# A change to a kernel

A Trainium2 kernel in raw Bass. Each change is traced through the code before it is run; then its result is given, and at the end why.

## The inputs

From the reference program:

~~~python
kernel_name = 'mk_perceiver_d1_seqx_r2_2d3ca2'
~~~

The reference program's inputs, by name, type and shape:

~~~text
x: float32 [64, 64, 512]
ctx_1024: float32 [64, 512, 512]
mask_1x1xSxS2_bk1: bool [1, 1, 64, 512]
L0_xattn_W_Q: float32 [512, 512]
L0_xattn_W_K: float32 [512, 512]
L0_xattn_W_V: float32 [512, 512]
L0_xattn_W_O: float32 [512, 512]
L0_attn_Wq: float32 [512, 512]
L0_attn_bq: float32 [512]
L0_attn_Wk: float32 [512, 512]
L0_attn_bk: float32 [512]
L0_attn_Wv: float32 [512, 512]
L0_attn_bv: float32 [512]
L0_attn_Wo: float32 [512, 512]
L0_attn_bo: float32 [512]
L0_ffn_W1: float32 [2048, 512]
L0_ffn_b1: float32 [2048]
L0_ffn_W2: float32 [512, 2048]
L0_ffn_b2: float32 [512]
~~~

## The kernel

This version passes the check below. Parts that the changes do not touch are left out, as marked.

~~~python
from collections import namedtuple
from contextlib import ExitStack
import concourse.bass as bass
import concourse.mybir as mybir
F32 = mybir.dt.float32
F32R = mybir.dt.float32r
I32 = mybir.dt.int32
U8 = mybir.dt.uint8
ALU = mybir.AluOpType
ACT = mybir.ActivationFunctionType
AXIS = mybir.AxisListType
P = 128
BATCHES, SEQ, D, KEYS = 64, 64, 512, 512
HEADS = 16
DK = D // HEADS
DC = D // P
PAIRS = HEADS // 2
TOKENS = BATCHES * SEQ
FF = 4 * D
FC = FF // P
# ... lines 21 to 25 left out
Unit = namedtuple("Unit", "half off")
def later(u, n):
    return Unit(u.half, u.off + n)
def parity(u):
    return u.off % 2
def number(u):
    return u.half * 2 + u.off
def is_unit(u, n):
    return isinstance(u.half, int) and number(u) == n
def total(u, per_unit, k=0):
    return u.half * (2 * per_unit) + (per_unit * u.off + k)
def total_of_parity(u, per_unit, k=0):
    return u.half * per_unit + (per_unit * (u.off // 2) + k)
def wait(eng, sem, value):
    if not (isinstance(value, int) and value <= 0):
        eng.wait_ge(sem, value)
class Banks:
    def __init__(self, prologue, full, last_but_one, last):
        self.prologue = prologue
        self.uses = {"full": full, "last_but_one": last_but_one, "last": last}
        self.first, self.per = len(prologue), len(full)
    def before(self, u, name=None, kind="full"):
# ... lines 48 to 52 left out
    def at(self, u, name, kind="full"):
        j = self.before(u, name, kind)
        earlier = (j + 1 - j % 2) // 2
        return j % 2, earlier if u is None else u.half * self.per + earlier
    def drained(self, bank, units=0):
# ... lines 58 to 69 left out
def build(nc, x, x_t, ctx, mask, w_cross, w_self, bq, bk, bv, bo, w1, b1, w2, b2,
# ... lines 71 to 74 left out
    with outer:
        def sem(name):
            return outer.enter_context(nc.semaphore(name))
        def sems(name):
            return [sem(f"{name}_{i}") for i in range(2)]
        def sb(stack, name, shape, dt=F32):
            return stack.enter_context(nc.sbuf_tensor(name, shape, dt))
        PJ = [outer.enter_context(nc.psum_tensor(f"project_{i}", [P, 512], F32)) for i in range(2)]
        S = outer.enter_context(nc.psum_tensor("scores", [P, 1024], F32))
        PT = outer.enter_context(nc.psum_tensor("probs_t_psum", [P, 1024], F32))
        PV = outer.enter_context(nc.psum_tensor("attended_t", [P, 2, 512], F32))
        YB = [S[:, 0:512], S[:, 512:1024], PT[:, 0:512], PT[:, 512:1024]]
        XB = [PV[:, 0, :], PV[:, 1, :]]
# ... lines 88 to 99 left out
        thresh = sb(outer, "thresholds", [P, 2, 2])
# ... lines 101 to 111 left out
        b1_sb = sb(outer, "b1_sb", [P, FC])
# ... lines 113 to 141 left out
        with ExitStack() as st:
            w_raw = sb(st, "ff_w_raw", [P, 2, FC, 512])
        f_weights = ExitStack()
        outer.enter_context(f_weights)
        w1_q = sb(f_weights, "w1_ternary", [P, DC, FF], F32R)
        w2_q = sb(f_weights, "w2_ternary", [P, FC, D], F32R)
        with ExitStack() as st:
            sw_hi = sb(st, "self_w_hi", [P, 4, DC, D], F32R)
            with ExitStack() as raw:
                sw_raw = sb(raw, "self_w_raw", [P, 4, DC, D])
            sw_lo = sb(st, "self_w_lo", [P, 4, DC, D], F32R)
            sq_t = sb(st, "self_q_t", [P, 2, DC, 4, SEQ])
            sk_t = sb(st, "self_k_t", [P, 2, DC, 4, SEQ])
            sres = sb(st, "self_residual", [P, 2, 2, D])
            sv = sb(st, "self_v", [P, 2, 2, D])
            sx = sb(st, "self_x", [P, 2, 2, D])
            sxn = sb(st, "self_x_norm", [P, 2, D])
            bv_sb = sb(st, "bv_sb", [P, D])
            bo_sb = sb(st, "bo_sb", [P, D])
            sxt_hi = sb(st, "self_xt_hi", [P, DC, 4 * SEQ], F32R)
            sxt_lo = sb(st, "self_xt_lo", [P, DC, 4 * SEQ], F32R)
            s_p = sb(st, "self_probs", [P, 1024])
            s_pt = sb(st, "self_probs_t", [P, 1024])
            sat_hi = sb(st, "self_at_hi", [P, DC, P], F32R)
            sat_lo = sb(st, "self_at_lo", [P, DC, P], F32R)
            f_scratch = sb(st, "ff_weight_scratch", [P, 512])
# ... lines 168 to 182 stand in the diff
        mask_in = sem("mask_in")
        mask_step = sem("mask_step")
        mask_counted = sem("mask_counted")
        flag_ready = sem("flag_ready")
        w_in = [sem(f"w_in_{n}") for n in range(4)]
        w_hi_ready = sem("w_hi_ready")
        w_lo_ready = sem("w_lo_ready")
        wq_sum = sem("wq_sum")
        wq_centred = sem("wq_centred")
        class Phase:
            def __init__(self, name):
                s = lambda n: sem(f"{name}_{n}")
# ... lines 195 to 223 left out
        ctx_hi_ready = sem("ctx_hi_ready")
        ctx_lo_ready = sem("ctx_lo_ready")
        G = Phase("self")
        self_bias_in = sem("self_bias_in")
        sw_in = [sem(f"sw_in_{n}") for n in range(4)]
        sw_hi_ready = [sem(f"sw_hi_ready_{n}") for n in range(4)]
        sw_lo_ready = [sem(f"sw_lo_ready_{n}") for n in range(4)]
        ff_bias_in = sem("ff_bias_in")
        fw_in = sems("fw_in")
        fw_summed = sem("fw_summed")
        fw_abs = sem("fw_abs")
        fw_total = sem("fw_total")
        fw_thresh = sem("fw_thresh")
        fw_neg = sem("fw_neg")
        fw_ready = sem("fw_ready")
        fx_in = sems("fx_in")
        f_stats, f_agg, f_eps, f_rstd, f_xn, f_res = (
            sem("f_stats"), sem("f_agg"), sem("f_eps"), sem("f_rstd"), sem("f_xn"), sem("f_res"))
        xb_full, xb_free, fxt_hi_ready = sem("xb_full"), sem("xb_free"), sem("fxt_hi_ready")
# ... lines 243 to 248 stand in the diff
        def split_products(e, out_ap, pairs, before_last=None, half_way=None):
            n = 0
            last = None
            for s_hi, s_lo, m_hi, m_lo in pairs:
# ... lines 253 to 315 left out
        S_UNITS, NT = TOKENS // (4 * SEQ), 2
# ... lines 317 to 344 left out
        SLOT = [(pair % 2) * 4 + pair // 2 for pair in range(PAIRS)]
# ... lines 346 to 350 left out
        def self_qk_products(e, bank, n, w, before_last=None):
            for i in range(2):
                cols = slice((2 * n + i) * P, (2 * n + i + 1) * P)
# ... lines 354 to 357 left out
        def self_v_products(e, bank, t, before_last=None):
            rows = slice(t * P, t * P + P)
# ... lines 360 to 362 left out
        def self_score_products(half, t):
            for c in range(DC):
                for b in range(2):
                    for r in range(4):
                        rows, at = slice(DK * r, DK * r + DK), SEQ * (r % 2)
# ... lines 368 to 380 left out
        def self_qk_copy(bank, half, name):
            n = int(name[1])
            dst, bias = (sq_t, bq_sb) if name[0] == "Q" else (sk_t, bk_sb)
            for i in range(2):
                last = nc.scalar.activation(
                    dst[:, half, 2 * n + i, :, :].rearrange("p b s -> p (b s)"),
                    PJ[bank][:, 256 * i:256 * i + 256], ACT.Identity,
                    bias=bias[:, 2 * n + i:2 * n + i + 1])
# ... lines 389 to 506 left out
            def v_proj(u, v, j, half_way=None):
                bank = begin(u, f"V{j}")
                split_products(e, PJ[bank][:], [
                    (ctx_hi[:, parity(v), j, c, :], ctx_lo[:, parity(v), j, c, :],
                     cw_hi[:, 2, c, :], cw_lo[:, 2, c, :])
                    for c in range(DC)], half_way=half_way).then_inc(C.pj_full[bank], 1)
# ... lines 513 to 558 left out
            def o_products(bank):
                return split_products(e, PJ[bank][0:K.tp, :], [
                    (cat_hi[:, c, 0:K.tp], cat_lo[:, c, 0:K.tp], cw_hi[:, 3, c, :], cw_lo[:, 3, c, :])
                    for c in range(DC)])
            def o_proj(u, t, kind):
                bank = begin(u, f"O{t}", kind)
                wait(e, C.at_lo, total(u, K.nt, t + 1))
                o_products(bank).then_inc(C.pj_full[bank], 1)
# ... lines 567 to 678 left out
            def full(u, name, kind="full"):
                bank, before = K.banks.at(u, name, kind)
                wait(e, C.pj_full[bank], before + 1)
                return bank
            def keys_out(u, v, m):
                bank = full(u, f"K{m}")
                nc.scalar.activation(ck_t[parity(v)][:, m, :, :].rearrange("p j k -> p (j k)"),
                                     PJ[bank][:], ACT.Copy).then_inc(C.pj_free[bank], 1)
# ... lines 687 to 690 left out
            def a_hi(u, t):
                wait(e, C.pv_done, total(u, 4, 4 // K.nt * (t + 1)))
                nc.scalar.activation(cat_hi[:, :, 0:K.tp], K.attended_t(t), ACT.Copy) \
                    .then_inc(C.at_hi, 1)
# ... lines 695 to 715 left out
            def probs_t_out(u, q):
                wait(e, C.pt_full, total(u, 4, q + 1))
                wait(e, C.pv_done, total(u, 4, q))
                nc.scalar.activation(c_pt[:], PT[:], ACT.Copy).then_inc(C.pt_ready, 1)
# ... lines 720 to 790 left out
        def cross_dve(e, K):
            def full(u, name, kind="full"):
                bank, before = K.banks.at(u, name, kind)
                wait(e, C.pj_full[bank], before + 1)
                return bank
# ... lines 796 to 809 left out
            def a_lo(u, t):
                wait(e, C.at_hi, total(u, K.nt, t + 1))
                nc.vector.tensor_tensor(cat_lo[:, :, 0:K.tp], K.attended_t(t),
                                        cat_hi[:, :, 0:K.tp].bitcast(F32),
                                        ALU.subtract).then_inc(C.at_lo, 1)
            def values_out(u, v, j):
                bank = full(u, f"V{j}")
                nc.vector.tensor_copy(cv[:, parity(v), j, :], PJ[bank][:]) \
                    .then_inc(C.pj_free[bank], 1)
# ... lines 819 to 836 left out
            def divide(u, q):
                divide_by_sums(e, C, lambda k: total(u, 4, q + k), groups,
                               c_row_sum[:, q % 2, 0:groups], c_row_scale[:, q % 2, 0:groups],
                               c_p[q % 2])
            def residual(u, t, kind="full"):
                bank = full(u, f"O{t}", kind)
                nc.vector.tensor_tensor(cx[parity(u)][0:K.tp, t, :], PJ[bank][0:K.tp, :],
                                        cx[parity(u)][0:K.tp, t, :], ALU.add) \
                    .then_inc(C.pj_free[bank], 1)
# ... lines 846 to 850 left out
            def step(u, kind):
                more, ahead = kind != "last", kind == "full"
# ... lines 853 to 896 left out
            def last_step(u):
# ... lines 898 to 930 left out
            first = Unit(0, 0)
# ... lines 932 to 947 left out
        def rstd_of(e, agg, eps, done, v, per, rows):
# ... lines 949 to 955 left out
        def cross_pool(e, K):
            def logit_scales(v):
# ... lines 958 to 965 left out
                for dst in range(2):
                    for src in range(2):
                        k = src if K.nt == 2 else 0
                        rows = slice(SEQ * k, SEQ * k + SEQ)
# ... lines 970 to 973 left out
            def step(u, kind):
                if kind != "last":
                    logit_scales(later(u, 1))
                if kind == "last_but_one":
                    rstd_of(e, G.agg, G.eps, G.rstd, S_FIRST, NT, P)
                if kind == "last":
                    self_w_lo(e, 2)
                    rstd_of(e, G.agg, G.eps, G.rstd, S_SECOND, NT, P)
                    e.wait_ge(self_bias_in, 80)
                    self_residuals(e, S_FIRST)
            logit_scales(Unit(0, 0))
            run_steps(e, K.units, step)
        F_UNITS, FT, LEAD = TOKENS // (4 * P), 4, 2
# ... lines 987 to 994 stand in the diff
                nc.vector.bn_stats(stats[:, t, :], fx[:, parity(v), t, :]).then_inc(f_stats, 1)
        def ff_ln_aggregate(e):
            for t in range(FT):
                nc.vector.bn_aggr(mean_var[:, t, :], stats[:, t, :]).then_inc(f_agg, 1)
        def ff_ln_normalise(e, v, t):
            wait(e, f_rstd, total(v, FT, t + 1))
            wait(e, xb_full, total(v, FT, t - 1))
# ... lines 1002 to 1030 stand in the diff
        def self_sync(e):
# ... lines 1032 to 1055 stand in the diff
            run_steps(e, S_UNITS, step)
            for i in range(2):
                e.wait_ge(G.stored[i], 16 * NT * S_UNITS // 2)
        def self_pe(e):
            def begin(u, name, kind="full"):
                bank, before = SB.at(u, name, kind)
                wait(e, G.pj_free[bank], before)
                return bank
            def x_transpose(u, v, t):
                bank = begin(u, f"X{t}")
                wait(e, G.xn, total(v, NT, t + 1))
                self_x_transposes(bank, t).then_inc(G.pj_full[bank], 1)
            def qk_proj(u, name, w, kind="full", before_last=None):
                bank = begin(u, name, kind)
                self_qk_products(e, bank, int(name[1]), w, before_last).then_inc(G.pj_full[bank], 1)
            def v_proj(u, t, kind="full", before_last=None):
                bank = begin(u, f"V{t}", kind)
                self_v_products(e, bank, t, before_last).then_inc(G.pj_full[bank], 1)
            def scores(u, t):
                wait(e, G.s_shifted, total(u, NT, t))
                self_score_products(parity(u), t).then_inc(G.s_full, 1)
# ... lines 1077 to 1083 left out
            def attend_waits(u, t):
                wait(e, G.at_lo, total(u, NT, t - 1))
                wait(e, G.pt_ready, total(u, NT, t + 1))
            def attend(u, t):
                for head in range(HEADS):
                    rows = slice(DK * (head % 4), DK * (head % 4) + DK)
                    for b in range(2):
                        keys = slice(SEQ * b, SEQ * b + SEQ)
                        col = (t * DC + head // 4) * SEQ
                        at = SLOT[head // 2] * P + SEQ * (head % 2)
                        last = nc.tensor.matmul(
                            PV[rows, b, col:col + SEQ],
# ... lines 1096 to 1138 stand in the diff
                if is_unit(u, 1):
                    e.wait_ge(fw_abs, 1)
# ... lines 1141 to 1151 stand in the diff
                bank, before = SB.at(u, name, kind)
                wait(e, G.pj_full[bank], before + 1)
                return bank
            def x_hi(u, v, t):
                bank = full(u, f"X{t}")
                self_x_hi(bank, t).then_inc(G.xt_hi, 1)
            def a_hi(u, kind):
                full(u, "O0", kind)
                wait(e, G.pv_done, total(u, NT, NT))
                nc.scalar.activation(by_batch(sat_hi), s_attended_t(1), ACT.Copy) \
                    .then_inc(G.at_hi, 1)
            def qk_out(u, v, name, kind="full"):
                bank = full(u, name, kind)
                self_qk_copy(bank, parity(v), name).then_inc(G.pj_free[bank], 1)
            def exponentials(u, t):
                wait(e, G.s_shifted, total(u, NT, t + 1))
                nc.scalar.activation(s_p[:], s_d[:], ACT.Exp, scale=SCORE_SCALE) \
                    .then_inc(G.p_ready, 1)
            def probs_t_out(u, t):
                wait(e, G.pt_full, total(u, NT, t + 1))
                wait(e, G.pv_done, total(u, NT, t))
                nc.scalar.activation(s_pt[:], PT[:], ACT.Copy).then_inc(G.pt_ready, 1)
            def magnitudes(u, first, last):
                if not (is_unit(u, 0) or is_unit(u, 1)):
                    return
                w = u.off
                if first == 0:
                    e.wait_ge(fw_in[w], 16)
                for n in range(first, last):
# ... lines 1181 to 1198 stand in the diff
                magnitudes(u, 9, 12)
                probs_t_out(u, 1)
                magnitudes(u, 12, 16)
                if kind == "full":
                    x_hi(u, later(u, 2), 0)
# ... lines 1204 to 1212 stand in the diff
                bank, before = SB.at(u, name, kind)
                wait(e, G.pj_full[bank], before + 1)
                return bank
            def x_lo(u, v, t):
                bank = full(u, f"X{t}")
                wait(e, G.xt_hi, total(v, NT, t + 1))
                self_x_lo(bank, t).then_inc(G.pj_free[bank], 1)
            def a_hi(u):
                wait(e, G.pv_done, total(u, NT, 1))
                nc.vector.tensor_copy(by_batch(sat_hi), s_attended_t(0)).then_inc(G.at_hi, 1)
            def a_lo(u, t):
                wait(e, G.at_hi, total(u, NT, t + 1))
                nc.vector.tensor_tensor(by_batch(sat_lo), s_attended_t(t),
                                        by_batch(sat_hi).bitcast(F32), ALU.subtract) \
                    .then_inc(G.at_lo, 1)
# ... lines 1228 to 1235 stand in the diff
                wait(e, G.s_full, total(u, NT, t + 1))
                nc.vector.reduce_max(row_max[:], rows(S), AXIS.X).then_inc(G.s_max, 1)
                wait(e, G.s_max, total(u, NT, t + 1))
                nc.vector.tensor_tensor(rows(s_d), rows(S),
                                        row_max[:].unsqueeze(2).to_broadcast([P, HEADS, SEQ]),
                                        ALU.subtract).then_inc(G.s_shifted, 1)
            def divide(u, t):
                wait(e, G.p_ready, total(u, NT, t + 1))
                nc.vector.reduce_sum(row_sum[:], s_p[:].rearrange("p (g k) -> p g k", g=HEADS), AXIS.X) \
# ... lines 1245 to 1248 left out
            def residual(u, t, kind):
                bank = full(u, f"O{t}", kind)
                if t == 0:
                    wait(e, G.res, total(u, NT, NT))
# ... lines 1253 to 1312 stand in the diff
                    e.wait_ge(fw_total, 1)
                    nc.vector.tensor_scalar(thresh[:, 0, :], W_SUMS, 0.5 / (D * FF),
                                            0.5 * QUANT_EPS, ALU.mult, ALU.add) \
                        .then_inc(fw_thresh, 1)
                    e.wait_ge(fw_thresh, 1)
# ... lines 1318 to 1328 stand in the diff
                if kind != "last":
                    self_residuals(e, later(u, 1))
                if kind == "full":
# ... lines 1332 to 1337 stand in the diff
                if kind == "full":
                    w = later(u, 2)
                    wait(e, f_xn, total(u, FT, FT))
                    wait(e, f_res, total(u, FT, FT))
                    for t in range(FT):
                        e.dma_start(fx[:, parity(w), t, :], f_x2[number(w), t]) \
                            .then_inc(fx_in[parity(w)], 16)
                for t in range(FT):
                    wait(e, y_new[t], total(u, 1, 1))
                    e.dma_start(f_out[number(u), t], fres[:, parity(u), t, :]) \
                        .then_inc(f_stored[parity(u)], 16)
            run_steps(e, F_UNITS, step)
# ... lines 1350 to 1376 stand in the diff
                    elif t == FT - 1:
                        last.then_inc(y_m, 1)
            def step(u, kind):
                v, more = later(u, 1), kind != "last"
                for m in range(FC):
                    if m + LEAD < FC:
                        hidden(u, m + LEAD)
                    elif more:
# ... lines 1385 to 1438 stand in the diff
                        if m == 1:
                            ff_ln_aggregate(e)
# ... lines 1441 to 1447 stand in the diff
                        wait(e, f_res, total(u, FT, FT))
# ... lines 1449 to 1459 stand in the diff
                wait(e, fx_in[parity(v)], total_of_parity(v, 16 * FT, 16 * FT))
                wait(e, f_stored[parity(v)], total_of_parity(v, 16 * FT))
                for t in range(FT):
                    e.tensor_tensor(fres[:, parity(v), t, :], fx[:, parity(v), t, :], b2_sb[:],
                                    ALU.add).then_inc(f_res, 1)
            def step(u, kind):
# ... lines 1466 to 1472 stand in the diff
        def choose(e, program):
            e.wait_ge(flag_ready, 1)
            only_last = e.value_load(flag_i[0:1, 0:1], min_val=0, max_val=1)
            with e.If(only_last):
# ... lines 1477 to 1482 left out
        def _(e):
            m = mask.rearrange("a b s k -> (a b s) k")
            for half in range(2):
                e.dma_start(mask_u8[SEQ * half:SEQ * half + SEQ, :], m).then_inc(mask_in, 16)
# ... lines 1487 to 1585 left out
~~~

## The check

Each version is built for the chip and then run in the instruction-level simulator with its race detector on. The run must end, and the outputs must be finite and agree with the reference within bounds. A version can fail by a data race, a semaphore race, a deadlock, NaN or inf, wrong values, a read of memory that it has not written, or a refusal by the build. The simulator fills memory that was never written with NaN and refuses most reads of bytes that still belong to an earlier tile.

## Change 1, to the kernel above

~~~diff
--- before.py
+++ after.py
@@ -168,15 +168,22 @@
             s_d = sb(st, "self_scores_shifted", [P, 1024])
         with ExitStack() as st:
             fx = sb(st, "ff_x", [P, 2, 4, D])
-            fxn = sb(st, "ff_x_norm", [P, 2, D])
-            b2_sb = sb(st, "b2_sb", [P, D])
-            sb(st, "ff_gap", [P, D])
-            h_hi = sb(st, "hidden_hi", [P, 4, 512], F32R)
+            fxt_1 = sb(st, "ff_xt_1", [P, 2, DC, 4 * P], F32R)
             fxt_0 = sb(st, "ff_xt_0", [P, 2, DC, 4 * P], F32R)
             fres = sb(st, "ff_residual", [P, 2, 4, D])
-            h_lo = sb(st, "hidden_lo", [P, 4, 512], F32R)
+            h_hi_a = sb(st, "hidden_hi_a", [P, 2, 512], F32R)
+            sb(st, "ff_gap_0", [P, 1024])
+            h_lo_a = sb(st, "hidden_lo_a", [P, 2, 512], F32R)
+            sb(st, "ff_gap_1", [P, 3072])
+            h_hi_b = sb(st, "hidden_hi_b", [P, 2, 512], F32R)
+            sb(st, "ff_gap_2", [P, 1024])
             h_raw = sb(st, "hidden", [P, 2, 512])
-            fxt_1 = sb(st, "ff_xt_1", [P, 2, DC, 4 * P], F32R)
+            h_lo_b = sb(st, "hidden_lo_b", [P, 2, 512], F32R)
+            fxn = sb(st, "ff_x_norm", [P, 2, D])
+            sb(st, "ff_gap_3", [P, D])
+            b2_sb = sb(st, "b2_sb", [P, D])
+            h_hi = [t[:, i, :] for t in (h_hi_a, h_hi_b) for i in range(2)]
+            h_lo = [t[:, i, :] for t in (h_lo_a, h_lo_b) for i in range(2)]
             fxt_hi = [t[:, 0] for t in (fxt_0, fxt_1)]
             fxt_lo = [t[:, 1] for t in (fxt_0, fxt_1)]
         const_ready = sem("const_ready")
@@ -243,6 +250,7 @@
         h_full, h_relu, h_hi_ready, h_lo_ready = (
             sem("h_full"), sem("h_relu"), sem("h_hi_ready"), sem("h_lo_ready"))
         y_m = sem("y_m")
+        last_o_full, last_o_free = sem("last_o_full"), sem("last_o_free")
         y_full = [sem(f"y_full_{t}") for t in range(4)]
         y_new = [sem(f"y_new_{t}") for t in range(4)]
         f_stored = sems("f_stored")
@@ -987,8 +995,21 @@
         f_x2 = x2.rearrange("(u t p) d -> u t p d", t=FT, p=P)
         f_out = out.rearrange("(u t p) d -> u t p d", t=FT, p=P)
         W_SUMS = PV[:, 0, 0:2]
-        flat_q = [t[:].rearrange("p a b -> p (a b)").rearrange("p (k n) -> p k n", n=512)
-                  for t in (w1_q, w2_q)]
+        by_row_tile = [
+            (w_raw[:, 0].rearrange("p k n -> p (k n)").rearrange("p (c m n) -> p m c n", c=DC, n=P),
+             w1_q[:].rearrange("p c (m n) -> p m c n", n=P)),
+            (w_raw[:, 1].rearrange("p m (c n) -> p m c n", n=P),
+             w2_q[:].rearrange("p m (c n) -> p m c n", n=P))]
+        def ternary(e, w, m, waits):
+            raw, quantised = by_row_tile[w]
+            below = f_scratch[:].rearrange("p (c n) -> p c n", c=DC)
+            wait(e, fw_ready, waits(w))
+            nc.vector.tensor_scalar(below, raw[:, m], thresh[:, 1, w:w + 1], None,
+                                    ALU.is_lt).then_inc(fw_neg, 1)
+            wait(e, fw_neg, waits(w + 1))
+            nc.vector.scalar_tensor_tensor(quantised[:, m], raw[:, m], thresh[:, 0, w:w + 1], below,
+                                           ALU.is_gt, ALU.subtract).then_inc(fw_ready, 1)
+        TERNARY_EARLY = S_UNITS - 4
         def ff_ln_statistics(e, v):
             wait(e, fx_in[parity(v)], total_of_parity(v, 16 * FT, 16 * FT))
             for t in range(FT):
@@ -1002,29 +1023,47 @@
             nc.vector.tensor_scalar(fxn[:, t % 2, :], fx[:, parity(v), t, :],
                                     mean_var[:, t, 0:1], rstd[:, t, :],
                                     ALU.subtract, ALU.mult).then_inc(f_xn, 1)
-        def ff_x_transpose(e, v, t):
-            wait(e, xb_free, total(v, FT, t - 1))
-            wait(e, f_xn, total(v, FT, t + 1))
+        def ff_x_transposes(bank, t):
             for c in range(DC):
-                last = nc.tensor.transpose(XB[t % 2][:, c * P:c * P + P],
+                last = nc.tensor.transpose(bank[:, c * P:c * P + P],
                                            fxn[:, t % 2, c * P:c * P + P], ident[:])
-            last.then_inc(xb_full, 1)
-        def ff_x_hi(e, v, t):
+            return last
+        def ff_x_hi(e, v, t, bank):
             wait(e, xb_full, total(v, FT, t + 1))
             nc.scalar.activation(fxt_hi[parity(v)][:, :, t * P:t * P + P],
-                                 XB[t % 2].rearrange("p (c s) -> p c s", c=DC),
+                                 bank.rearrange("p (c s) -> p c s", c=DC),
                                  ACT.Copy).then_inc(fxt_hi_ready, 1)
-        def ff_x_lo(e, v, t):
+        def ff_x_lo(e, v, t, bank):
             wait(e, fxt_hi_ready, total(v, FT, t + 1))
             nc.vector.tensor_tensor(fxt_lo[parity(v)][:, :, t * P:t * P + P],
-                                    XB[t % 2].rearrange("p (c s) -> p c s", c=DC),
+                                    bank.rearrange("p (c s) -> p c s", c=DC),
                                     fxt_hi[parity(v)][:, :, t * P:t * P + P].bitcast(F32),
                                     ALU.subtract).then_inc(xb_free, 1)
+        def ff_hidden_products(v, m):
+            cols = slice(m * P, m * P + P)
+            for c in range(DC):
+                for x_t in (fxt_hi, fxt_lo):
+                    last = nc.tensor.matmul(PJ[m % 2][:], w1_q[:, c, cols], x_t[parity(v)][:, c, :],
+                                            start=(c == 0 and x_t is fxt_hi),
+                                            stop=(c == DC - 1 and x_t is fxt_lo))
+            return last
+        def ff_relu(e, v, m):
+            wait(e, h_full, total(v, FC, m + 1))
+            wait(e, h_lo_ready, total(v, FC, m - 1))
+            nc.scalar.activation(h_raw[:, m % 2, :], PJ[m % 2][:], ACT.Relu,
+                                 bias=b1_sb[:, m:m + 1]).then_inc(h_relu, 1)
+        def ff_split_hidden(e, v, m):
+            wait(e, h_relu, total(v, FC, m + 1))
+            nc.vector.tensor_copy(h_hi[m % 4], h_raw[:, m % 2, :]).then_inc(h_hi_ready, 1)
+            wait(e, h_hi_ready, total(v, FC, m + 1))
+            nc.vector.tensor_tensor(h_lo[m % 4], h_raw[:, m % 2, :],
+                                    h_hi[m % 4].bitcast(F32), ALU.subtract).then_inc(h_lo_ready, 1)
         LAST_TILE, ALL_TILES = Cross(1), Cross(KEY_TILES)
         block = outer.enter_context(nc.Block())
         s_full_uses = ["Q0", "Q1", "K0", "K1", "V0", "V1", "X0", "O0", "X1", "O1"]
         SB = Banks(["Y1", "O1"], s_full_uses,
-                   [n for n in s_full_uses if n[0] != "X"], [n for n in s_full_uses if n[0] == "O"])
+                   ["Q0", "Q1", "K0", "K1", "O0", "O1"], ["V0", "V1", "O0"])
+        F_FIRST = Unit(0, 0)
         by_batch = lambda a: a[:].rearrange("p c (b s) -> p b c s", s=SEQ)
         s_attended_t = lambda t: (PV[:, :, 256 * t:256 * t + 256]
                                   .rearrange("p b (c s) -> p b c s", s=SEQ))
@@ -1032,24 +1071,29 @@
             def step(u, kind):
                 if kind == "full" and not is_unit(u, 0):
                     load_self_x(e, later(u, 2))
-                elif kind == "last":
-                    bank, before = SB.at(later(u, -1), "V1", "last_but_one")
-                    wait(e, G.pj_free[bank], before + 1)
+                if not is_unit(u, 0):
+                    store(later(u, -1), 1, "last_but_one" if kind == "last" else "full")
+                if kind == "last_but_one":
                     for i in range(2):
-                        e.wait_ge(G.stored[i], 16 * NT * (S_UNITS // 2 - 1))
+                        e.wait_ge(G.stored[i], 16 * NT * (S_UNITS // 2 - 2))
+                    for n, name in ((0, "Q1"), (1, "K1")):
+                        bank, before = SB.at(u, name, kind)
+                        e.wait_ge(G.pj_free[bank], before + 1)
+                        for t in range(FT):
+                            e.dma_start(fx[:, n, t, :], f_x2[n, t]).then_inc(fx_in[n], 16)
+                if kind == "last":
+                    e.wait_ge(G.res, NT * S_UNITS)
                     e.dma_start(b2_sb[:], b2.unsqueeze(0).to_broadcast([P, D])) \
                         .then_inc(ff_bias_in, 16)
-                    for n in range(2):
-                        for t in range(FT):
-                            e.dma_start(fx[:, n, t, :], f_x2[n, t]).then_inc(fx_in[n], 16)
-                if not is_unit(u, 0):
-                    store(later(u, -1), 1, "last_but_one" if kind == "last" else "full")
                 store(u, 0, kind)
                 if kind == "last":
                     store(u, 1, kind)
             def store(u, t, kind):
-                bank, before = SB.at(u, f"O{t}", kind)
-                wait(e, G.pj_free[bank], before + 1)
+                if kind == "last" and t == 1:
+                    e.wait_ge(last_o_free, 1)
+                else:
+                    bank, before = SB.at(u, f"O{t}", kind)
+                    wait(e, G.pj_free[bank], before + 1)
                 e.dma_start(s_x2[number(u), t], sres[:, parity(u), t, :]) \
                     .then_inc(G.stored[parity(u)], 16)
             e.dma_start(w_raw[:, 1].rearrange("p k n -> p (k n)"), w2).then_inc(fw_in[1], 16)
@@ -1096,43 +1140,77 @@
                             sv[keys, parity(u), t, DK * head:DK * head + DK],
                             s_pt[keys, at:at + SEQ], start=True, stop=True)
                 last.then_inc(G.pv_done, 1)
+            def o_products(out):
+                return split_products(e, out, [
+                    (sat_hi[:, c, :], sat_lo[:, c, :], sw_hi[:, 3, c, :], sw_lo[:, 3, c, :])
+                    for c in range(DC)])
             def o_proj(u, t, kind):
                 bank = begin(u, f"O{t}", kind)
                 wait(e, G.at_lo, total(u, NT, t + 1))
-                split_products(e, PJ[bank][:], [
-                    (sat_hi[:, c, :], sat_lo[:, c, :], sw_hi[:, 3, c, :], sw_lo[:, 3, c, :])
-                    for c in range(DC)]).then_inc(G.pj_full[bank], 1)
+                o_products(PJ[bank][:]).then_inc(G.pj_full[bank], 1)
+            def ff_xt(t):
+                wait(e, xb_free, t - 1)
+                e.wait_ge(f_xn, t + 1)
+                ff_x_transposes(PJ[t % 2][:], t).then_inc(xb_full, 1)
+            def ff_hidden(m):
+                ff_hidden_products(F_FIRST, m).then_inc(h_full, 1)
+            def last_step(u):
+                before = later(u, -1)
+                scores(u, 0)
+                v_proj(u, 0, "last")
+                o_proj(before, 1, "last_but_one")
+                scores(u, 1)
+                v_proj(u, 1, "last")
+                for name in ("V0", "V1"):
+                    bank, uses = SB.at(u, name, "last")
+                    e.wait_ge(G.pj_free[bank], uses + 1)
+                for t in range(2):
+                    ff_xt(t)
+                transposes(u, 0)
+                attend_waits(u, 0)
+                attend(u, 0)
+                for t in range(2, FT):
+                    ff_xt(t)
+                e.wait_ge(xb_free, FT - 1)
+                o_proj(u, 0, "last")
+                transposes(u, 1)
+                e.wait_ge(xb_free, FT)
+                e.wait_ge(fw_ready, 2 * TERNARY_EARLY)
+                bank, uses = SB.at(u, "O0", "last")
+                e.wait_ge(G.pj_free[bank], uses + 1)
+                ff_hidden(0)
+                attend_waits(u, 1)
+                attend(u, 1)
+                ff_hidden(1)
+                e.wait_ge(G.at_lo, NT * S_UNITS)
+                o_products(XB[0]).then_inc(last_o_full, 1)
             def step(u, kind):
                 more = kind != "last"
+                if not more:
+                    last_step(u)
+                    return
                 if not is_unit(u, 0):
                     scores(u, 0)
-                    o_proj(later(u, -1), 1, "last_but_one" if kind == "last" else "full")
-                    if more:
-                        qk_proj(u, "Q0", 0, kind)
-                if more:
-                    qk_proj(u, "Q1", 0, kind)
+                    o_proj(later(u, -1), 1, "full")
+                    qk_proj(u, "Q0", 0, kind)
+                qk_proj(u, "Q1", 0, kind)
                 scores(u, 1)
                 transposes(u, 0)
-                if more:
-                    qk_proj(u, "K0", 1, kind, lambda: attend_waits(u, 0))
-                else:
-                    attend_waits(u, 0)
+                qk_proj(u, "K0", 1, kind, lambda: attend_waits(u, 0))
                 attend(u, 0)
-                if more:
-                    qk_proj(u, "K1", 1, kind)
+                qk_proj(u, "K1", 1, kind)
+                if kind == "full":
                     v_proj(u, 0, kind)
-                transposes(u, 1)
-                if more:
+                    transposes(u, 1)
                     v_proj(u, 1, kind, lambda: attend_waits(u, 1))
-                    if kind == "full":
-                        x_transpose(u, later(u, 2), 0)
+                    x_transpose(u, later(u, 2), 0)
                     attend(u, 1)
                     if is_unit(u, 0):
                         e.wait_ge(sw_lo_ready[3], 1)
                     o_proj(u, 0, kind)
-                    if kind == "full":
-                        x_transpose(u, later(u, 2), 1)
+                    x_transpose(u, later(u, 2), 1)
                 else:
+                    transposes(u, 1)
                     o_proj(u, 0, kind)
                     attend_waits(u, 1)
                     attend(u, 1)
@@ -1141,11 +1219,6 @@
                     nc.tensor.matmul(W_SUMS, ones[:], abs_total[:], start=True, stop=True) \
                         .then_inc(fw_total, 1)
                     e.wait_ge(fw_thresh, 1)
-                if kind == "last":
-                    e.wait_ge(G.at_lo, NT * S_UNITS)
-                    for t in range(2):
-                        ff_x_transpose(e, Unit(0, 0), t)
-                    o_proj(u, 1, kind)
             run_steps(e, S_UNITS, step)
         def self_act(e):
             def full(u, name, kind="full"):
@@ -1181,18 +1254,31 @@
                     wait(e, fw_summed, w * FC + n)
                     nc.scalar.activation(f_scratch[:], w_raw[:, w, n, :], ACT.Abs,
                                          accum_out=abs_sum[:, w, n:n + 1]).then_inc(fw_summed, 1)
+            def last_step(u):
+                exponentials(u, 0)
+                for t in range(2):
+                    ff_x_hi(e, F_FIRST, t, PJ[t][:])
+                probs_t_out(u, 0)
+                exponentials(u, 1)
+                for t in range(2, FT):
+                    ff_x_hi(e, F_FIRST, t, PJ[t % 2][:])
+                probs_t_out(u, 1)
+                ff_relu(e, F_FIRST, 0)
+                a_hi(u, "last")
+                ff_relu(e, F_FIRST, 1)
             def step(u, kind):
-                v, more = later(u, 1), kind != "last"
+                v = later(u, 1)
+                if kind == "last":
+                    last_step(u)
+                    return
                 exponentials(u, 0)
                 magnitudes(u, 0, 3)
-                if more:
-                    qk_out(u, v, "Q0", kind)
-                    qk_out(u, v, "Q1", kind)
+                qk_out(u, v, "Q0", kind)
+                qk_out(u, v, "Q1", kind)
                 magnitudes(u, 3, 6)
                 probs_t_out(u, 0)
                 exponentials(u, 1)
-                if more:
-                    qk_out(u, v, "K0", kind)
+                qk_out(u, v, "K0", kind)
                 if is_unit(u, 0):
                     self_w_hi(e, 3)
                 magnitudes(u, 6, 9)
@@ -1204,9 +1290,6 @@
                 a_hi(u, kind)
                 if kind == "full":
                     x_hi(u, later(u, 2), 1)
-                if kind == "last":
-                    for t in range(2):
-                        ff_x_hi(e, Unit(0, 0), t)
             run_steps(e, S_UNITS, step)
         def self_dve(e):
             def full(u, name, kind="full"):
@@ -1228,8 +1311,8 @@
             def keys_out(u, v, kind="full"):
                 bank = full(u, "K1", kind)
                 self_k1_copy(bank, parity(v)).then_inc(G.pj_free[bank], 1)
-            def values_out(u, v, t, kind="full"):
-                bank = full(u, f"V{t}", kind)
+            def values_out(u, v, t):
+                bank = full(u, f"V{t}") if u is not None else full(v, f"V{t}", "last")
                 self_v_copy(bank, parity(v), t).then_inc(G.pj_free[bank], 1)
             def maxima(u, t):
                 rows = lambda a: a[:].rearrange("p (g k) -> p g k", g=HEADS)
@@ -1253,60 +1336,67 @@
                 nc.vector.tensor_tensor(sres[:, parity(u), t, :], PJ[bank][:],
                                         sres[:, parity(u), t, :], ALU.add) \
                     .then_inc(G.pj_free[bank], 1)
-            def ternary(k, waits):
-                for w in range(2):
-                    wait(e, fw_ready, waits(w))
-                    nc.vector.tensor_scalar(f_scratch[:], w_raw[:, w, k, :], thresh[:, 1, w:w + 1],
-                                            None, ALU.is_lt).then_inc(fw_neg, 1)
-                    wait(e, fw_neg, waits(w + 1))
-                    nc.vector.scalar_tensor_tensor(flat_q[w][:, k, :], w_raw[:, w, k, :],
-                                                   thresh[:, 0, w:w + 1],
-                                                   f_scratch[:], ALU.is_gt, ALU.subtract) \
-                        .then_inc(fw_ready, 1)
-            def make_ternary(k):
-                ternary(k, lambda n: 2 * k + n)
+            def last_step(u):
+                maxima(u, 0)
+                values_out(None, u, 0)
+                divide(u, 0)
+                residual(later(u, -1), 1, "last_but_one")
+                maxima(u, 1)
+                values_out(None, u, 1)
+                for t in range(2):
+                    ff_x_lo(e, F_FIRST, t, PJ[t][:])
+                for t in range(2, FT):
+                    ff_ln_normalise(e, F_FIRST, t)
+                a_hi(u)
+                a_lo(u, 0)
+                divide(u, 1)
+                for t in range(2, FT):
+                    ff_x_lo(e, F_FIRST, t, PJ[t % 2][:])
+                residual(u, 0, "last")
+                ff_split_hidden(e, F_FIRST, 0)
+                a_lo(u, 1)
+                ff_split_hidden(e, F_FIRST, 1)
+                e.wait_ge(last_o_full, 1)
+                nc.vector.tensor_tensor(sres[:, parity(u), 1, :], XB[0], sres[:, parity(u), 1, :],
+                                        ALU.add).then_inc(last_o_free, 1)
             def step(u, kind):
-                v, more, w = later(u, 1), kind != "last", later(u, 2)
+                v, w = later(u, 1), later(u, 2)
+                if kind == "last":
+                    last_step(u)
+                    return
                 maxima(u, 0)
                 if not is_unit(u, 0):
-                    residual(later(u, -1), 1, "last_but_one" if kind == "last" else "full")
+                    residual(later(u, -1), 1, "full")
                 if kind == "full":
                     self_ln_statistics(e, w)
                     wait(e, G.stats, total(w, NT, NT))
-                elif kind == "last_but_one":
-                    make_ternary(S_UNITS - 4)
-                    make_ternary(S_UNITS - 3)
-                elif kind == "last":
-                    ff_ln_statistics(e, Unit(0, 0))
-                    e.wait_ge(f_stats, FT)
-                    ff_ln_aggregate(e)
                 divide(u, 0)
                 if kind == "full":
                     self_ln_aggregate(e)
                     self_ln_normalise(e, w)
                 maxima(u, 1)
-                if kind == "last_but_one":
-                    make_ternary(S_UNITS - 2)
                 a_hi(u)
                 a_lo(u, 0)
                 divide(u, 1)
-                if more:
-                    keys_out(u, v, kind)
-                    values_out(u, v, 0, kind)
-                    values_out(u, v, 1, kind)
+                keys_out(u, v, kind)
                 if kind == "full":
+                    values_out(u, v, 0)
+                    values_out(u, v, 1)
                     x_lo(u, w, 0)
-                if kind == "full" and not (isinstance(u.half, int)):
-                    ternary(number(u) - 2, lambda n: total(u, 2, n - 4))
-                if kind == "last_but_one":
-                    make_ternary(S_UNITS - 1)
-                if kind == "last":
-                    for t in range(2):
-                        ff_ln_normalise(e, Unit(0, 0), t)
+                    if not isinstance(u.half, int):
+                        for n in range(2):
+                            ternary(e, n, number(u) - 2, lambda k: total(u, 2, k - 4))
+                else:
+                    ff_ln_statistics(e, F_FIRST)
+                    e.wait_ge(f_stats, FT)
+                    ff_ln_aggregate(e)
                 residual(u, 0, kind)
                 a_lo(u, 1)
                 if kind == "full":
                     x_lo(u, w, 1)
+                else:
+                    for t in range(2):
+                        ff_ln_normalise(e, F_FIRST, t)
                 if is_unit(u, 1):
                     e.wait_ge(fw_summed, 2 * FC)
                     nc.vector.reduce_sum(abs_total[:], abs_sum[:], AXIS.X).then_inc(fw_abs, 1)
@@ -1318,11 +1408,6 @@
                     nc.vector.tensor_scalar(thresh[:, 1, :], thresh[:, 0, :], -1.0, None, ALU.mult) \
                         .then_inc(fw_thresh, 1)
                     e.wait_ge(fw_thresh, 2)
-                if kind == "last":
-                    for t in range(2):
-                        ff_ln_normalise(e, Unit(0, 0), t + 2)
-                        ff_x_lo(e, Unit(0, 0), t)
-                    residual(u, 1, kind)
             run_steps(e, S_UNITS, step)
         def self_pool(e):
             def step(u, kind):
@@ -1332,6 +1417,8 @@
                     rstd_of(e, G.agg, G.eps, G.rstd, later(u, 2), NT, P)
                 if is_unit(u, 0):
                     self_w_lo(e, 3)
+                if kind == "last_but_one":
+                    rstd_of(e, f_agg, f_eps, f_rstd, F_FIRST, FT, P)
             run_steps(e, S_UNITS, step)
         def ff_sync(e):
             def step(u, kind):
@@ -1350,27 +1437,30 @@
             for i in range(2):
                 e.wait_ge(f_stored[i], 16 * FT * F_UNITS // 2)
         def ff_pe(e):
+            def x_transpose(v, t):
+                wait(e, xb_free, total(v, FT, t - 1))
+                if is_unit(v, 1) and t == 0:
+                    e.wait_ge(last_o_free, 1)
+                wait(e, f_xn, total(v, FT, t + 1))
+                ff_x_transposes(XB[t % 2], t).then_inc(xb_full, 1)
             def hidden(v, m):
                 wait(e, h_relu, total(v, FC, m - 1))
                 if m == 0:
                     wait(e, xb_free, total(v, FT, FT))
-                cols = slice(m * P, m * P + P)
-                for c in range(DC):
-                    for x_t in (fxt_hi, fxt_lo):
-                        last = nc.tensor.matmul(PJ[m % 2][:], w1_q[:, c, cols],
-                                                x_t[parity(v)][:, c, :],
-                                                start=(c == 0 and x_t is fxt_hi),
-                                                stop=(c == DC - 1 and x_t is fxt_lo))
-                last.then_inc(h_full, 1)
+                if is_unit(v, 0) and m >= TERNARY_EARLY:
+                    e.wait_ge(fw_ready, 2 * m + 1)
+                ff_hidden_products(v, m).then_inc(h_full, 1)
             def contract(u, m):
                 wait(e, h_lo_ready, total(u, FC, m + 1))
+                if is_unit(u, 0) and m >= TERNARY_EARLY:
+                    e.wait_ge(fw_ready, 2 * m + 2)
                 for t in range(FT):
                     if m == 0:
                         wait(e, y_new[t], total(u, 1))
                     rows = slice(t * P, t * P + P)
-                    nc.tensor.matmul(YB[t], h_hi[:, m % 4, rows], w2_q[:, m, :],
+                    nc.tensor.matmul(YB[t], h_hi[m % 4][:, rows], w2_q[:, m, :],
                                      start=(m == 0), stop=False)
-                    last = nc.tensor.matmul(YB[t], h_lo[:, m % 4, rows], w2_q[:, m, :],
+                    last = nc.tensor.matmul(YB[t], h_lo[m % 4][:, rows], w2_q[:, m, :],
                                             start=False, stop=(m == FC - 1))
                     if m == FC - 1:
                         last.then_inc(y_full[t], 1)
@@ -1385,54 +1475,33 @@
                         hidden(v, m + LEAD - FC)
                     contract(u, m)
                     if more and m in (3, 5, 7, 9):
-                        ff_x_transpose(e, v, (m - 3) // 2)
-            for t in range(2, FT):
-                ff_x_transpose(e, Unit(0, 0), t)
-            e.wait_ge(fw_ready, 2 * FC)
-            bank, before = SB.at(Unit(S_UNITS // 2 - 1, 1), "O1", "last")
-            e.wait_ge(G.pj_free[bank], before + 1)
-            for m in range(LEAD):
-                hidden(Unit(0, 0), m)
+                        x_transpose(v, (m - 3) // 2)
             run_steps(e, F_UNITS, step)
         def ff_act(e):
-            def relu(v, m):
-                wait(e, h_full, total(v, FC, m + 1))
-                wait(e, h_lo_ready, total(v, FC, m - 1))
-                nc.scalar.activation(h_raw[:, m % 2, :], PJ[m % 2][:], ACT.Relu,
-                                     bias=b1_sb[:, m:m + 1]).then_inc(h_relu, 1)
             def step(u, kind):
                 v, more = later(u, 1), kind != "last"
                 for m in range(FC):
                     if m + LEAD < FC:
-                        relu(u, m + LEAD)
+                        ff_relu(e, u, m + LEAD)
                     elif more:
-                        relu(v, m + LEAD - FC)
+                        ff_relu(e, v, m + LEAD - FC)
                     if more and m in (3, 5, 7, 9):
-                        ff_x_hi(e, v, (m - 3) // 2)
-            for t in range(2, FT):
-                ff_x_hi(e, Unit(0, 0), t)
-            for m in range(LEAD):
-                relu(Unit(0, 0), m)
-            for i in range(2):
-                e.wait_ge(G.stored[i], 16 * NT * S_UNITS // 2)
+                        t = (m - 3) // 2
+                        ff_x_hi(e, v, t, XB[t % 2])
             run_steps(e, F_UNITS, step)
         def ff_dve(e):
-            def split_hidden(v, m):
-                wait(e, h_relu, total(v, FC, m + 1))
-                nc.vector.tensor_copy(h_hi[:, m % 4, :], h_raw[:, m % 2, :]).then_inc(h_hi_ready, 1)
-                wait(e, h_hi_ready, total(v, FC, m + 1))
-                nc.vector.tensor_tensor(h_lo[:, m % 4, :], h_raw[:, m % 2, :],
-                                        h_hi[:, m % 4, :].bitcast(F32),
-                                        ALU.subtract).then_inc(h_lo_ready, 1)
             def step(u, kind):
                 v, more = later(u, 1), kind != "last"
                 for m in range(FC):
                     if more and m == 1:
                         wait(e, f_stats, total(v, FT, FT))
                     if m + LEAD < FC:
-                        split_hidden(u, m + LEAD)
+                        ff_split_hidden(e, u, m + LEAD)
                     elif more:
-                        split_hidden(v, m + LEAD - FC)
+                        ff_split_hidden(e, v, m + LEAD - FC)
+                    if is_unit(u, 0) and 1 <= m <= 2 * (FC - TERNARY_EARLY):
+                        n = 2 * TERNARY_EARLY + m - 1
+                        ternary(e, n % 2, n // 2, lambda k: n - n % 2 + k)
                     if more:
                         if m == 0:
                             ff_ln_statistics(e, v)
@@ -1441,7 +1510,8 @@
                         if m in (2, 4, 6, 8):
                             ff_ln_normalise(e, v, (m - 2) // 2)
                         if m in (3, 5, 7, 9):
-                            ff_x_lo(e, v, (m - 3) // 2)
+                            t = (m - 3) // 2
+                            ff_x_lo(e, v, t, XB[t % 2])
                 for t in range(FT):
                     wait(e, y_full[t], total(u, 1, 1))
                     if t == 0:
@@ -1449,11 +1519,6 @@
                     nc.vector.tensor_tensor(fres[:, parity(u), t, :], YB[t],
                                             fres[:, parity(u), t, :], ALU.add) \
                         .then_inc(y_new[t], 1)
-            first = Unit(0, 0)
-            for t in range(2, FT):
-                ff_x_lo(e, first, t)
-            for m in range(LEAD):
-                split_hidden(first, m)
             run_steps(e, F_UNITS, step)
         def ff_pool(e):
             def residuals(v):
@@ -1466,7 +1531,7 @@
                 if kind != "last":
                     rstd_of(e, f_agg, f_eps, f_rstd, later(u, 1), FT, P)
                     residuals(later(u, 1))
-            rstd_of(e, f_agg, f_eps, f_rstd, Unit(0, 0), FT, P)
+            e.wait_ge(last_o_free, 1)
             e.wait_ge(ff_bias_in, 16)
             residuals(Unit(0, 0))
             run_steps(e, F_UNITS, step)
~~~

### Trace

1. Hunks in order.
- FF buffers are re-laid: fx, fxt_1, fxt_0, fres, h_hi/h_lo split into a/b with gaps, fxn, b2_sb.
- Semaphores last_o_full and last_o_free are added.
- `ternary` goes by row tile, and twelve tiles are early.
- FF helpers take a bank.
- SB's use lists for the last two units change.
- self_sync loads fx one step earlier and b2 after G.res.
- PE, ACT and DVE get `last_step`, which uses PJ for FF transposes and hidden 0/1, and XB[0] for the last O1.
- Pool computes the FF rstd in unit 14.
- ff_pe, ff_act and ff_dve lose their prologues; ff_dve finishes ternary tiles 12 to 15.

2. Layout, as byte offsets from the shared base after w2_q.
- Self: sw_hi 0, sw_lo 32768, sq_t 65536, sk_t 73728, sres 81920, sv 90112, sx 98304, sxn 106496, bv 110592, bo 112640, sxt_hi 114688, onward to f_scratch 135168 and s_d up to 141312.
- FF: fx 0, fxt_1 16384, fxt_0 32768, fres 49152, h_hi_a 65536, gap_0 69632, h_lo_a 73728, gap_1 77824, h_hi_b 90112, gap_2 94208, h_raw 98304, h_lo_b 102400, fxn 106496, gap_3 110592, b2 112640, end 114688.
The FF set is smaller than the self set, so space is no question. The gaps cover unit 15's halves of sq, sk and sv, all of sres, and bv.

3. Does the early fx load destroy live weights? fx[:,0] covers sw_hi w=0 (Q) and fx[:,1] covers w=1 (K). S_UNITS is 16, and the load sits in unit 14, behind `pj_free[bank], before + 1` for Q1 and then K1, the last projections with those weights. Q0 and K0 precede them on PE. Closed.

4. Is the wait `16 * NT * (S_UNITS // 2 - 2)` = 192 ambiguous while later stores are in flight? The loads read tokens 0 to 1023, self units 0 to 3. 192 stands for six units per parity, through 10 and 11. Stores of 12 and 13 may be in flight; the Trainium skill's DMA page warns that two DMAs sharing a semaphore can fill a count early. Units 12 and 13 reuse the sres halves of 10 and 11, so their residuals must follow those stores; the wait itself stands in self_residuals, whose body is left out. The old code's 224 wait stood in the same relation to unit 14's store. The printed lines show no new overlap of increments.

5. FF reads in unit 14. DVE calls ff_ln_statistics after keys_out, so the sync wait for K1 cannot cycle. It waits fx_in[0] ≥ 64, met by four DMAs. Pool's rstd_of waits f_agg 4. fxn overlays sxn; sxn's last reader is unit 15's X transposes in step 13, and DVE has already waited pj_full for X1 in x_lo. Closed.

6. Bank order in SB. Prologue 2 and full 10 are even, so unit 14 starts at bank 0: Q0 0, Q1 1, K0 0, K1 1, O0 0, O1 1; unit 15: V0 0, V1 1, O0 0. PE issues O0(14), V0, O1(14), V1: per bank the order holds. Each begin waits for the earlier free. V0 and V1 read unit 15's sxt, which step 14 does not overwrite.

7. PJ in the last step. PE waits V0 and V1 free, then xt0 goes to PJ[0] and xt1 to PJ[1]. xt2 waits xb_free 1 and xt3 waits 2. O0 waits xb_free 3 and so finds PJ[0] read. hidden 0 waits xb_free 4, fw_ready 24 and O0's pj_free. hidden 1 takes PJ[1] after xb_free 4. No reader remains in either bank.

8. Is there a deadlock among the three last_step orders?
- DVE: maxima0 needs scores0; V0; divide0 needs ACT's exp0; residual(14,1) needs O1; maxima1 needs scores1, which needs s_shifted 31; V1.
- PE then releases xt0 and xt1, whose f_xn 1 and 2 came from step 14.
- ACT makes x_hi 0,1; DVE x_lo 0,1 and normalise 2,3 (xb_full 1 and 2).
- PE transposes, ACT pt_ready, attend0; DVE a_hi, a_lo0; ACT exp1; divide1; xt2, xt3; x_hi; x_lo.
- O0, residual0, transposes1; hidden0, relu0; attend1, ACT a_hi, DVE split0 and a_lo1; hidden1, relu1, split1; at_lo 32; last O.
Every wait names something earlier in this list.

9. Last O1 in XB[0] = PV bank 0. `G.at_lo, NT * S_UNITS` = 32 implies a_lo(15,1) has read PV, after ACT's a_hi. DVE reads the result after last_o_full. FF unit 1's first transpose into XB waits last_o_free. This keeps the PSUM page's bank collision out.

10. Overlays in the FF part of the last step.
- fxt_0 covers sw_lo Q/K, finished in unit 14.
- fres covers sw_lo V/O; ff_pool waits last_o_free.
- fxt_1 covers sw_hi V/O; unit 1's x_hi follows the transpose that waits last_o_free.
- h_hi_a and h_lo_a cover parity-0 halves of sq and sk, and unit 15 has parity 1.
- h_hi_b covers sv half 0, last read by attend(14).
- h_raw and h_lo_b cover sx; residual(15,0) waited G.res 32, which PE and then ACT inherit through O0's pj_free and h_full.
- b2 covers bo, behind G.res 32.
The removed ff_act wait on G.stored guarded stores from sres; nothing in FF now lies there.

11. Ternary in place. w_raw is freed before w1_q and w2_q, so they share bytes. Is row-tile order still element for element in place? w1: flat (c m n) against [c, (m n)], identical; w2: [m, (c n)], identical. So tile m rewrites only its own bytes. Counts: units 2 to 13 give n = 0 to 11; waits are 2n and 2n+1, ending at 24. In FF, m = 1 to 8 gives 24 to 31 with waits n and n+1. hidden(12) waits 25 and contract(12) waits 26. DVE made these by m = 2, while PE reaches hidden(12) at m = 10. f_scratch at 135168 lies beyond FF's end, so it remains free for use.

12. h ring: h_hi[m % 4] is rewritten after relu m, after hidden m, which PE issues behind contract m-3; TensorE matmuls complete in program order by the skill's TensorE page. `contract` at m = 0 writes S and PT; DVE's maxima precede h_lo_ready, and attend1 waited ACT's copy of PT. YB is safe. Unit 1's mean_var and rstd are rewritten only after normalise 2,3 on DVE.

13. Weighing: no step found a fault. The riskiest new access is the last O1 into PV bank 0, closed by `e.wait_ge(G.at_lo, NT * S_UNITS)` and `e.wait_ge(last_o_free, 1)`; next is the early fx load over sw_hi, closed by the Q1/K1 pj_free waits. A pass is forecast, with some doubt left for omitted helper lines.

Verdict before the run: it passes the check (chance of passing: 83 in 100).

### Result

The version failed with a data race.

~~~text
RaceCondition: Single-core race (core 0)
READ(self_k_t) without proper synchronization with prior op WRITE(self_k_t) which is DVE instruction #1039, but this READ is only synchronized with DVE instructions through #1038.
Prior Instruction I-4150 : DVE TensorScalarPtr wait:S[self_pj_full_1]>=73 out=[dt.float32@self_k_t_set+1536:[[2048, 128], [1, 256]]] in=[dt.float32@project_1_set:[[512, 128], [1, 256]], dt.float32@bk_sb_set+2:[[4, 128], [1, 1]]] op0=AluOpType.add reverse0=False op1=AluOpType.bypass reverse1=False apply_transpose=False is_tensor_scalar_addr=False is_scalar_tensor_tensor=False is_tensor_tensor_scan=False negate_second_output=False 
Current Instruction I-11075 :  PE Matmult out=[dt.float32@scores_set+256:[[1024, 64], [1, 64]]] in=[dt.float32@self_k_t_set+1536:[[2048, 32], [1, 64]], dt.float32@self_q_t_set+1536:[[2048, 32], [1, 64]]] start_tensor_calc=True stop_tensor_calc=True tile_size=(32, 64) tile_position=(0, 0) 
~~~

## Trying a fix

The READ is PE instruction I-11075: a score matmul into scores at offset 256. The prior WRITE is DVE #1039, I-4150, waiting self_pj_full_1 >= 73. Offset 1536 in self_k_t is 1024 for parity 1 plus 512 for chunk 2, so the WRITE is unit 14's K1 copy for unit 15. SB.at gives j = 5, hence 7 * 10 + 2 = 72 earlier uses of bank 1 and full count 73. The change cut V0, V1 from last_but_one, so O0 takes bank 0 after K1, and no later begin on bank 1 precedes scores(u, 0) in last_step. Formerly V1's begin waited for K1's copy; now O1's begin does, but follows those scores. PE must wait pj_free[1] >= 73 before them. A wait there keeps the new order; moving O1 first would not. K0 is covered by O0's begin, Q1 by K1's, and V0, V1 by explicit waits.

~~~diff
--- before.py
+++ after.py
@@ -1157,4 +1157,6 @@
             def last_step(u):
                 before = later(u, -1)
+                bank, uses = SB.at(before, "K1", "last_but_one")
+                e.wait_ge(G.pj_free[bank], uses + 1)
                 scores(u, 0)
                 v_proj(u, 0, "last")
~~~

The wait becomes pj_free[1] >= 73, the increment that self_k1_copy carries and the count self_sync already uses for K1. Engine order then covers both score tiles of unit 15. No cycle arises: DVE's keys_out in step 14 needs K1 and earlier work only, all issued by PE before last_step. The remaining risk is a second fault in the many overlays or the left-out helpers that this race hid. Chance of passing: 86 in 100.

The patched version passed the check.

The patched version passed the check, which bears out the added wait; it was not run on a chip. The patch cures the fault. Only `scores(u, 0)` and what PE issues behind it are held for K1's copy. The score products for chunks 2 and 3 need that order; those for chunks 0 and 1 do not read K1's result but wait too, as they did in the passing kernel. No part of the change is given up. The "j = 5" rests on the left-out body of `before`; the message's 73 agrees with it.

## Why change 1 failed

The deciding rule, from the skill's overview page, is that engines run independently and meet only through semaphores. In the passing kernel, `v_proj(u, 1, kind, ...)` in unit 14 took bank 1, and its begin waited for K1's `pj_free`. The `G.s_shifted` 30 that `scores(u, 0)` waits for is met before `keys_out` on DVE. A chip would be exposed: PE could read old keys (not run).

The trace in hindsight. Step 6 is where the fault was missed: "Each begin waits for the earlier free" holds, but it checked bank reuse only and did not ask which data `pj_free` had also guarded. Step 8 wrote "maxima0 needs scores0" without asking what scores0 needs beyond `s_shifted`. Step 3 found a K1 wait, but on the sync queue, ahead of the fx load, which does not hold PE.

The printed diff shows `last_step` opening with `scores(u, 0)`, whose only wait is `wait(e, G.s_shifted, total(u, NT, t))`. DVE's printed order, `maxima(u, 1)`, `a_hi`, `a_lo(u, 0)`, `divide(u, 1)`, `keys_out`, puts the K1 write after everything that this count covers. Step 13's forecast of a pass therefore fell, and the access that it called the riskiest was not the one that raced.

To carry over. When an instruction that waits for a shared buffer to be free is moved or removed, check which later reads behind it on that engine relied on its wait to prove that an earlier result had been copied out.
